# A change to a kernel

A Trainium2 kernel in raw Bass. Each change is traced through the code before it is run; then its result is given, and at the end why.

## The inputs

From the reference program:

~~~python
kernel_name = 'mk_prb_d1_jaxref_r4_38b7f1'
~~~

The reference program's inputs, by name, type and shape:

~~~text
L0_attn_x: float32 [2, 2048, 256]
L0_attn_time_decay: float32 [256]
L0_attn_time_first: float32 [256]
L0_attn_key_w: float32 [256, 256]
L0_attn_value_w: float32 [256, 256]
L0_attn_recep_w: float32 [256, 256]
L0_attn_out_w: float32 [256, 256]
L0_ffn_gate_w: float32 [8, 256]
L0_ffn_gate_b: float32 [8]
L0_ffn_w1: float32 [8, 256, 256]
L0_ffn_b1: float32 [8, 256]
L0_ffn_w3: float32 [8, 256, 256]
L0_ffn_b3: float32 [8, 256]
L0_ffn_w2: float32 [8, 256, 256]
L0_ffn_b2: float32 [8, 256]
L0_ffn_ws1: float32 [512, 256]
L0_ffn_bs1: float32 [512]
L0_ffn_ws3: float32 [512, 256]
L0_ffn_bs3: float32 [512]
L0_ffn_ws2: float32 [256, 512]
L0_ffn_bs2: float32 [256]
~~~

## The kernel

This version passes the check below. Parts that the changes do not touch are left out, as marked.

~~~python
from contextlib import ExitStack
import concourse.bass as bass
from concourse import mybir
F32 = mybir.dt.float32
F32R = mybir.dt.float32r
BF16 = mybir.dt.bfloat16
I32 = mybir.dt.int32
ALU = mybir.AluOpType
ACT = mybir.ActivationFunctionType
AX_X = mybir.AxisListType.X
ds = bass.ds
P = 128
B, T, C = 2, 2048, 256
TOK = B * T
E, TOPK = 8, 2
FF, SF = 256, 512
KC = C // P
KS = SF // P
TIMES = 256
STEP = B * TIMES
NSTEP = T // TIMES
Q = STEP // P
NT = TOK // P
HALF = TIMES // P
# ... lines 25 to 30 stand in the diff
    def __init__(self, u, r, n):
        self.u, self.r, self.n = u, r, n
    def plus(self, d):
        q, r = divmod(self.r + d, self.n)
        return At(self.u + q if q else self.u, r, self.n)
    @property
    def i(self):
        return self.u * self.n + self.r
    def uses(self, bufs):
        assert self.n % bufs == 0
        return self.u * (self.n // bufs) + self.r // bufs
    def buf(self, bufs):
        return self.r % bufs
def at_least(eng, sem, value):
    if isinstance(value, int) and value <= 0:
        return
    eng.wait_ge(sem, value)
def rounds(eng, n, count, body):
    for r in range(n):
        body(At(0, r, n))
    with eng.Fori(1, count // n - 1) as u:
        for r in range(n):
            body(At(u, r, n))
    for r in range(n):
        body(At(count // n - 1, r, n))
class Own:
    def __init__(self, eng, sem):
        self.eng, self.sem, self.n = eng, sem, 0
    def mark(self, ins):
        ins.then_inc(self.sem, 1)
        self.n += 1
    def wait(self):
        self.eng.wait_ge(self.sem, self.n)
    def link(self, ins):
        self.mark(ins)
        self.wait()
class OwnIn:
    def __init__(self, eng, sem, at, per, done=0):
        self.eng, self.sem, self.base, self.per, self.n = eng, sem, at.i * per + done, per, 0
    def mark(self, ins):
        ins.then_inc(self.sem, 1)
        self.n += 1
    def wait(self):
        self.eng.wait_ge(self.sem, self.base + self.n)
    def link(self, ins):
        self.mark(ins)
        self.wait()
    def close(self):
        assert self.n == self.per, (self.n, self.per)
# ... lines 80 to 85 stand in the diff
            return stack.enter_context(nc.sbuf_tensor(name, shape, dt))
        ident = sb("ident", [P, P], F32)
        slots = sb("slots", [P, TOPK, NT], I32)
        gates = sb("gates", [P, TOPK, NT], F32)
        tile_tok = sb("tile_tok", [P, TILES], I32)
        tile_exp = sb("tile_exp", [P, TILES], I32)
        raw_vr = sb("raw_vr", [P, KC, 2 * C], F32)
        raw_o = sb("raw_o", [P, KC, C], F32)
        raw_s13 = sb("raw_s13", [P, KC, 2 * SF], F32)
        raw_s2 = sb("raw_s2", [P, KS, C], F32)
        vec_tf = sb("vec_tf", [P, KC], F32)
        vec_td = sb("vec_td", [P, KC], F32)
# ... lines 98 to 100 left out
        with ExitStack() as experts:
            w_hi = sb("w_hi", [P, E, KC, WALL], F32R, experts)
# ... lines 103 to 123 stand in the diff
            return ctx.enter_context(nc.sbuf_tensor(name, shape, dt))
        def bank(name, shape):
            return ctx.enter_context(nc.psum_tensor(name, shape, F32))
        def sem(name):
            return ctx.enter_context(nc.semaphore(name))
# ... lines 129 to 146 left out
        before = sb("before", [P, P], BF16)
# ... lines 148 to 182 left out
        s_small = sem("s_small")
# ... lines 184 to 212 left out
        with nc.Block() as block:
            @block.sync
            def _(sp):
                def load_x(a):
                    at_least(sp, s_xn, a.i - 1)
                    for b in range(B):
                        sp.dma_start(xin[a.buf(2)][:, b * HALF:(b + 1) * HALF, :],
                                     xv[ds(a.i, 1), :, b, :, :].rearrange("o p h c -> p (o h) c")
                                     ).then_inc(s_xin[a.buf(2)], 16)
                def load_w(a):
                    at_least(sp, s_whi, a.i - 1)
                    at_least(sp, s_wlo, a.i - 1)
                    sp.dma_start(w_raw[a.buf(2)][:], wv[ds(a.i, 1)].rearrange("o p k n -> p (o k) n")
                                 ).then_inc(s_w[a.buf(2)], 16)
                load_x(At(0, 0, 2))
# ... lines 228 to 237 stand in the diff
                        sp.dma_start(xnv[ds(a.i, 1), :, b, :, :].rearrange("o p h c -> p (o h) c"),
                                     xn[a.buf(2)][:, b * HALF:(b + 1) * HALF, :]
                                     ).then_inc(s_xout[a.buf(2)], 16)
                    if more:
                        load_x(a.plus(2))
                    at_least(sp, s_xT, a.i + 1)
# ... lines 244 to 251 stand in the diff
                    step(At(u, 0, 2))
# ... lines 253 to 258 stand in the diff
                sp.dma_start(bias[0:1, :].rearrange("o (p r) -> o p r", p=P), b_hi[:].bitcast(F32)).then_inc(s_bias, 16)
                sp.dma_start(bias[1:2, :].rearrange("o (p r) -> o p r", p=P), b_lo[:].bitcast(F32)).then_inc(s_bias, 16)
                for b in range(2):
                    sp.wait_ge(s_xout[b], NSTEP // 2 * 32)
                    sp.wait_ge(s_Tout[b], NSTEP // 2 * 16)
                sp.wait_ge(s_bias, 32)
            @block.gpsimd
            def _(pool):
# ... lines 267 to 280 left out
                def split(a):
                    pool.wait_ge(s_whi, a.i + 1)
                    nc.gpsimd.tensor_tensor(w_lo[:, ds(a.i, 1)].rearrange("p o k n -> p (o k) n"),
                                            w_raw[a.buf(2)][:],
                                            w_hi[:, ds(a.i, 1)].rearrange("p o k n -> p (o k) n").bitcast(F32),
                                            ALU.subtract).then_inc(s_wlo, 1)
                rounds(pool, 2, E, split)
            @block.scalar
            def _(act):
# ... lines 290 to 292 left out
                def step(a, more=True):
                    if more:
                        root(a.plus(1))
                    act.wait_ge(s_T, a.i + 1)
                    at_least(act, s_Tout[a.buf(2)], a.uses(2) * 16)
                    at_least(act, s_L, a.i - 1)
# ... lines 299 to 304 stand in the diff
                root(At(0, 0, 2))
                step(At(0, 0, 2))
                step(At(0, 1, 2))
                with act.Fori(1, NSTEP // 2 - 1) as u:
                    step(At(u, 0, 2))
                    step(At(u, 1, 2))
                step(At(NSTEP // 2 - 1, 0, 2))
# ... lines 312 to 317 stand in the diff
                    pe.wait_ge(s_xn, a.i + 1)
                    at_least(pe, s_xT, a.i - 1)
                    for k in range(KC):
                        for q in range(Q):
                            mm = nc.tensor.transpose(ps_T[a.buf(2)][k][:, q * P:(q + 1) * P],
                                                     xn[a.buf(2)][:, q, k * P:(k + 1) * P], ident[:])
                    mm.then_inc(s_T, 1)
                def gate(a):
                    pe.wait_ge(s_xT, a.i + 1)
                    at_least(pe, s_Lc, a.i - 1)
                    for q in range(Q):
                        for k in range(KC):
                            mm = nc.tensor.matmul(ps_L[a.buf(2)][:, q, :],
                                                  xT[a.buf(2)][:, k, q * P:(q + 1) * P], gw[:, k, :],
# ... lines 332 to 338 stand in the diff
                turn(At(1, 0, 2))
                gate(At(0, 1, 2))
                turn(At(1, 1, 2))
                gate(At(1, 0, 2))
                with pe.Fori(2, NSTEP // 2) as u:
                    turn(At(u, 0, 2))
# ... lines 345 to 361 left out
            def _(dve):
# ... lines 363 to 373 left out
                def measure(a):
                    own = OwnIn(dve, s_stat, a, PER)
                    dve.wait_ge(s_xin[a.buf(2)], (a.uses(2) + 1) * 32)
                    for q in range(Q):
                        ins = nc.vector.bn_stats(stats[a.buf(2)][:, q, :], xin[a.buf(2)][:, q, :])
                    own.link(ins)
                    dve.sem_inc(s_go, 1)
                    for q in range(Q):
                        ins = nc.vector.bn_aggr(mv[a.buf(2)][:, q, :], stats[a.buf(2)][:, q, :])
# ... lines 383 to 387 left out
                def norm(a):
# ... lines 389 to 394 left out
                    for q in range(Q):
                        ins = nc.vector.tensor_scalar(xn[a.buf(2)][:, q, :], xin[a.buf(2)][:, q, :],
                                                      mv[a.buf(2)][:, q, 0:1], rstd[a.buf(2)][:, q:q + 1],
                                                      ALU.subtract, ALU.mult)
                    ins.then_inc(s_xn, 1)
                def take(a):
                    dve.wait_ge(s_L, a.i + 1)
# ... lines 402 to 408 stand in the diff
                measure(At(0, 0, 2))
# ... lines 410 to 414 left out
                with dve.Fori(1, NSTEP // 2 - 1) as u:
# ... lines 416 to 428 left out
                def wide(ap):
                    return ap[:, :, None].broadcast_to([P, NT, E])
# ... lines 431 to 434 left out
                nc.vector.tensor_tensor(work[:], logits[:], wide(red[:]), ALU.subtract).then_inc(s_shift, 1)
# ... lines 436 to 456 left out
                own.link(nc.vector.tensor_tensor_scan(out=filled[:].rearrange("p e j -> p (e j)"),
                                                      data0=keep[:].rearrange("p e j -> p (e j)"),
                                                      data1=ps_cnt[:, 1, :], initial=0.0,
# ... lines 460 to 465 left out
                own.link(nc.vector.tensor_tensor_scan(out=last[:], data0=ones_f[:, 0:E], data1=ntile[:],
                                                      initial=0.0, op0=ALU.mult, op1=ALU.add))
# ... lines 468 to 481 left out
                for n in range(PAIRS // BATCH):
# ... lines 483 to 495 left out
                    nc.vector.tensor_tensor(hot_tok[n % 2][:], hot_tile[:],
                                            token[:, tj:tj + BATCH][:, :, None].broadcast_to([P, BATCH, TILES]),
                                            ALU.mult).then_inc(s_hot, 1)
                own.link(nc.vector.tensor_tensor(tile_no[:, :, 0:E - 1],
                                                 lane[:, 0:TILES][:, :, None].broadcast_to([P, TILES, E - 1]),
                                                 last[:, None, 0:E - 1].broadcast_to([P, TILES, E - 1]),
                                                 ALU.is_ge))
                own.link(nc.vector.tensor_reduce(tok_f[:], tile_no[:, :, 0:E - 1], AX_X, ALU.add))
                own.link(nc.vector.tensor_copy(tile_exp[:], tok_f[:]))
# ... lines 505 to 511 stand in the diff
        def bank(name, shape):
            return ctx.enter_context(nc.psum_tensor(name, shape, F32))
        def sem(name):
            return ctx.enter_context(nc.semaphore(name))
        NG = 4
        picked = [sb(f"picked{b}", [P, 1], I32) for b in range(NG)]
        xg = [sb(f"xg{b}", [P, C], F32) for b in range(NG)]
# ... lines 519 to 521 left out
        hid = [sb(f"hid{b}", [P, FF], F32) for b in range(2)]
# ... lines 523 to 528 stand in the diff
        ps_y = [bank(f"ps_y{b}", [P, C]) for b in range(2)]
        c_idx = sem("c_idx")
        c_go = sem("c_go")
        c_gath = [sem(f"c_gath{b}") for b in range(NG)]
# ... lines 533 to 541 left out
        c_y = sem("c_y")
# ... lines 543 to 548 stand in the diff
                for dst, src in loads:
                    sp.dma_start(dst, src).then_inc(c_ld, 16)
# ... lines 551 to 557 stand in the diff
            @block.gpsimd
            def _(pool):
                def gather(a):
                    at_least(pool, c_tx, a.i - NG + 1)
                    nc.gpsimd.tensor_copy(picked[a.buf(NG)][:], tile_tok[:, ds(a.i, 1)]).then_inc(c_idx, 1)
                    pool.wait_ge(c_idx, a.i + 1)
                    pool.sem_inc(c_go, 1)
                    pool.indirect_dma_start(
# ... lines 566 to 572 stand in the diff
                    pe.wait_ge(c_gath[a.buf(NG)], (a.uses(NG) + 1) * 16)
                    at_least(pe, c_xlo, a.i - 1)
                    for k in range(KC):
                        mm = nc.tensor.transpose(ps_x[a.buf(2)][:, k, :], xg[a.buf(NG)][:, k * P:(k + 1) * P],
                                                 ident[:])
                    mm.then_inc(c_tx, 1)
# ... lines 579 to 589 left out
                def up(a):
# ... lines 591 to 593 left out
                    three(ps_g[a.buf(2)][:], x_hi[a.buf(2)], x_lo[a.buf(2)], e, slice(0, 2 * FF)).then_inc(c_g, 1)
                def turn_h(a):
                    pe.wait_ge(c_h, a.i + 1)
                    at_least(pe, c_hlo, a.i - 1)
                    for k in range(KC):
                        mm = nc.tensor.transpose(ps_h[a.buf(2)][:, k, :], hid[a.buf(2)][:, k * P:(k + 1) * P],
                                                 ident[:])
                    mm.then_inc(c_th, 1)
                def down(a):
                    e = expert(a)
# ... lines 604 to 620 stand in the diff
                    for r in range(4):
                        tile(At(u, r, 4))
                for r in range(4):
                    tile(At(TILES // 4 - 1, r, 4), left=3 - r)
                down(At(TILES // 4 - 1, 3, 4))
            @block.scalar
            def _(act):
                def cut_x(a):
                    act.wait_ge(c_tx, a.i + 1)
                    at_least(act, c_g, a.i - 1)
                    nc.scalar.activation(x_hi[a.buf(2)][:], ps_x[a.buf(2)][:], ACT.Copy).then_inc(c_xhi, 1)
# ... lines 632 to 639 left out
                def result(a):
# ... lines 641 to 662 stand in the diff
            @block.vector
            def _(dve):
                def cut_x(a):
                    dve.wait_ge(c_xhi, a.i + 1)
                    at_least(dve, c_g, a.i - 1)
                    nc.vector.tensor_tensor(x_lo[a.buf(2)][:], ps_x[a.buf(2)][:], x_hi[a.buf(2)][:].bitcast(F32),
                                            ALU.subtract).then_inc(c_xlo, 1)
                def hidden(a):
                    dve.wait_ge(c_silu, a.i + 1)
                    at_least(dve, c_th, a.i - 1)
                    nc.vector.tensor_tensor(hid[a.buf(2)][:], ps_g[a.buf(2)][:, FF:2 * FF], act1[a.buf(2)][:],
                                            ALU.mult).then_inc(c_h, 1)
                def cut_h(a):
                    dve.wait_ge(c_hhi, a.i + 1)
# ... lines 677 to 699 stand in the diff
            return ctx.enter_context(nc.sbuf_tensor(name, shape, dt))
        def bank(name, shape):
            return ctx.enter_context(nc.psum_tensor(name, shape, F32))
        def sem(name):
            return ctx.enter_context(nc.semaphore(name))
# ... lines 705 to 708 left out
        splits = [(raw_vr, vr_hi, vr_lo), (raw_s13, s13_hi, s13_lo), (raw_o, o_hi, o_lo), (raw_s2, s2_hi, s2_lo)]
        xT = [sb(f"col{b}", [P, KC, STEP], F32) for b in range(2)]
        x_hi = [sb(f"col_hi{b}", [P, KC, STEP], F32R) for b in range(2)]
        x_lo = [sb(f"col_lo{b}", [P, KC, STEP], F32R) for b in range(2)]
# ... lines 713 to 731 stand in the diff
        th = sb("th", [P, KC, B, TIMES], F32)
        rw = sb("rw", [P, KC, B, TIMES], F32)
# ... lines 734 to 752 left out
        b_xb = sem("b_xb")
# ... lines 754 to 766 stand in the diff
        b_shi = sem("b_shi")
        b_slo = sem("b_slo")
# ... lines 769 to 778 stand in the diff
            body(At(0, 1, 2), False, 2)
            with eng.Fori(1, NSTEP // 2 - 1) as u:
# ... lines 781 to 784 left out
        with nc.Block() as block:
            @block.sync
            def _(sp):
                def load_cols(a):
                    at_least(sp, b_xhi, a.i - 1)
                    at_least(sp, b_xlo, a.i - 1)
                    sp.dma_start(xT[a.buf(2)][:].rearrange("p k n -> p (k n)"),
                                 xT_d[:, ds(a.i, 1), :].rearrange("p o n -> p (o n)")).then_inc(b_xT[a.buf(2)], 16)
                def load_rows(a):
                    at_least(sp, b_ost[a.buf(2)], a.uses(2) * 32)
                    for b in range(B):
# ... lines 796 to 808 stand in the diff
                                     res[a.buf(2)][:, b * HALF:(b + 1) * HALF, :]).then_inc(b_ost[a.buf(2)], 16)
                    if left > 1:
                        load_rows(a.plus(2))
                steps(sp, step)
                for b in range(2):
                    sp.wait_ge(b_ost[b], NSTEP // 2 * 32)
            @block.gpsimd
            def _(pool):
                def gather(a):
                    at_least(pool, b_fin, a.i * Q - Q)
                    nc.gpsimd.tensor_copy(picked[a.buf(2)][:], slots[:, :, ds(a.i * Q, Q)]).then_inc(b_idx, 1)
                    pool.wait_ge(b_idx, a.i + 1)
                    pool.sem_inc(b_go, 1)
                    for k in range(TOPK):
                        for q in range(Q):
                            pool.indirect_dma_start(
                                out=yg[a.buf(2)][:, k, q, :], out_offset=None, in_=y_d[:, :],
                                in_offset=bass.IndirectOffsetOnAxis(ap=picked[a.buf(2)][:, k, q:q + 1], axis=0)
                            ).then_inc(b_gath[a.buf(2)], 16)
                def cut(a):
                    pool.wait_ge(b_xhi, a.i + 1)
                    at_least(pool, b_z, a.i * KS - KS)
                    nc.gpsimd.tensor_tensor(x_lo[a.buf(2)][:], xT[a.buf(2)][:], x_hi[a.buf(2)][:].bitcast(F32),
                                            ALU.subtract).then_inc(b_xlo, 1)
                def bias(a):
                    pool.wait_ge(b_res[a.buf(2)], (a.uses(2) + 1) * 32)
                    nc.gpsimd.tensor_tensor(res[a.buf(2)][:], res[a.buf(2)][:],
                                            row_b2[:, None, :].broadcast_to([P, Q, C]), ALU.add).then_inc(b_xb, 1)
# ... lines 837 to 844 left out
            def _(pe):
                def three(out, w_hi, w_lo, x_hi, x_lo, start, stop):
                    nc.tensor.matmul(out, w_hi, x_hi, start=start, stop=False)
                    nc.tensor.matmul(out, w_hi, x_lo, start=False, stop=False)
                    return nc.tensor.matmul(out, w_lo, x_hi, start=False, stop=stop)
                def columns(out, hi, lo, n0, xh, xl):
# ... lines 851 to 853 left out
# ... lines 854 to 860 stand in the diff
# ... lines 861 to 901 left out
            def _(act):
                def cut_x(a):
# ... lines 904 to 914 stand in the diff
                    nc.scalar.activation(th[:].rearrange("p k b t -> p k (b t)"), ps_r[:], ACT.Tanh, scale=0.5
# ... lines 916 to 930 left out
                def step(a, first, left):
                    receive(a)
# ... lines 933 to 940 stand in the diff
# ... lines 941 to 943 left out
# ... lines 944 to 1009 stand in the diff
                    at_least(dve, b_ahi, a.i)
                    nc.vector.scalar_tensor_tensor(
                        out=rw[:].rearrange("p k b t -> p (k b t)"), in0=th[:].rearrange("p k b t -> p (k b t)"),
                        scalar=1.0, in1=part_a[:].rearrange("p k b t -> p (k b t)"), op0=ALU.add, op1=ALU.mult
                    ).then_inc(b_rw, 1)
                def sum_up(a):
                    buf = a.buf(2)
                    dve.wait_ge(b_xb, a.i + 1)
                    dve.wait_ge(b_gath[buf], (a.uses(2) + 1) * 16 * TOPK * Q)
                    own = OwnIn(dve, b_slot, a, TOPK)
                    for k in range(TOPK):
                        for q in range(Q):
                            ins = nc.vector.scalar_tensor_tensor(
# ... lines 1023 to 1031 left out
                def cut_a(a):
                    dve.wait_ge(b_ahi, a.i + 1)
                    nc.vector.tensor_tensor(a_lo[:], rw[:].rearrange("p k b t -> p k (b t)"), a_hi[:].bitcast(F32),
                                            ALU.subtract).then_inc(b_alo, 1)
                def hidden(a, m):
# ... lines 1037 to 1039 left out
                    nc.vector.scalar_tensor_tensor(out=hid[m % 2][:], in0=ps_w[m % 2 * 2 + 1][:],
                                                   scalar=vec_b3[:, m:m + 1], in1=act1[m % 2][:],
                                                   op0=ALU.add, op1=ALU.mult).then_inc(b_h, 1)
                def cut_s(a, m):
                    dve.wait_ge(b_shi, a.i * KS + m + 1)
                    nc.vector.tensor_tensor(s_lo[:, m, :], hid[m % 2][:], s_hi[:, m, :].bitcast(F32), ALU.subtract
                                            ).then_inc(b_slo, 1)
                def step(a, first, left):
                    time_mix(a)
# ... lines 1049 to 1075 stand in the diff
def kernel(**inputs):
# ... lines 1077 to 1110 left out
~~~

## The check

Each version is built for the chip and then run in the instruction-level simulator with its race detector on. The run must end, and the outputs must be finite and agree with the reference within bounds. A version can fail by a data race, a semaphore race, a deadlock, NaN or inf, wrong values, a read of memory that it has not written, or a refusal by the build. The simulator fills memory that was never written with NaN and refuses most reads of bytes that still belong to an earlier tile.

## Change 1, to the kernel above

~~~diff
--- before.py
+++ after.py
@@ -25,6 +25,8 @@
 WALL = 2 * FF + C
 TILES = -(-(TOK * TOPK // P + E - 1) // 4) * 4
 EPS = 1e-5
+PIECE = 128
+NPIECE = T // PIECE
 PAIRS = TOPK * NT
 BATCH = 8
 class At:
@@ -80,6 +82,7 @@
 def build(nc, x, decay, first, wvr, wo, gate_w, gate_b, w_all, b_all, ws13, bs1, bs3, ws2, bs2, out):
     xn_d = nc.dram_tensor("xn_rows", (TOK, C), F32, kind="Internal").ap()
     xT_d = nc.dram_tensor("xn_columns", (P, NSTEP, KC * STEP), F32, kind="Internal").ap()
+    tab_d = nc.dram_tensor("mix_tables", (T // PIECE, P, 4, KC, PIECE), F32, kind="Internal").ap()
     y_d = nc.dram_tensor("expert_rows", (TILES * P, C), F32, kind="Internal").ap()
     with ExitStack() as kept:
         def sb(name, shape, dt, stack=kept):
@@ -103,21 +106,19 @@
             w_lo = sb("w_lo", [P, E, KC, WALL], F32R, experts)
             bias_hl = sb("bias_hl", [2, E, WALL], F32R, experts)
             ones2 = sb("ones2", [2, P], F32R, experts)
-            route(nc, x, gate_w, gate_b, w_all, b_all, xn_d, xT_d, ident, slots, gates, tile_tok,
+            route(nc, x, first, decay, vec_tf, vec_td, gate_w, gate_b, w_all, b_all, xn_d, xT_d, ident, slots, gates, tile_tok,
                   tile_exp, w_hi, w_lo, bias_hl, ones2, raw_s13)
-            run_experts(nc, xn_d, y_d, ident, tile_tok, tile_exp, w_hi, w_lo, bias_hl, ones2,
+            run_experts(nc, xn_d, y_d, tab_d, vec_tf, vec_td, ident, tile_tok, tile_exp, w_hi, w_lo, bias_hl, ones2,
                         [(raw_vr[:], wvr.rearrange("(k p) n -> p k n", p=P)),
                          (raw_o[:], wo.rearrange("(k p) n -> p k n", p=P)),
                          (raw_s13[:], ws13.rearrange("(k p) n -> p k n", p=P)),
                          (raw_s2[:], ws2.rearrange("(k p) n -> p k n", p=P)),
-                         (vec_tf[:], first),
-                         (vec_td[:], decay),
                          (vec_b1[:], bs1),
                          (vec_b3[:], bs3),
                          (row_b2[:], bs2.rearrange("(a n) -> a n", a=1).broadcast_to([P, C]))])
-        mix(nc, x, xT_d, y_d, out, slots, gates, raw_vr, raw_o, raw_s13, raw_s2, vec_tf, vec_td,
+        mix(nc, x, xT_d, y_d, tab_d, out, slots, gates, raw_vr, raw_o, raw_s13, raw_s2,
             vec_b1, vec_b3, row_b2)
-def route(nc, x, gate_w, gate_b, w_all, b_all, xn_d, xT_d, ident, slots, gates, tile_tok,
+def route(nc, x, first, decay, vec_tf, vec_td, gate_w, gate_b, w_all, b_all, xn_d, xT_d, ident, slots, gates, tile_tok,
           tile_exp, w_hi, w_lo, bias_hl, ones2, spare):
     with ExitStack() as ctx:
         def sb(name, shape, dt):
@@ -228,10 +229,10 @@
                 sp.dma_start(gw[:], gate_w).then_inc(s_small, 16)
                 sp.dma_start(gb[:], gate_b.rearrange("(a n) -> a n", a=1).broadcast_to([P, E])
                              ).then_inc(s_small, 16)
+                sp.dma_start(vec_tf[:], first).then_inc(s_small, 16)
+                sp.dma_start(vec_td[:], decay).then_inc(s_small, 16)
                 sp.dma_start(b_raw[:], b_all.rearrange("(p r) -> p r", p=P)).then_inc(s_small, 16)
                 load_x(At(0, 1, 2))
-                load_w(At(0, 0, 2))
-                load_w(At(0, 1, 2))
                 def step(a, more=True):
                     at_least(sp, s_xn, a.i + 1)
                     for b in range(B):
@@ -244,8 +245,6 @@
                     sp.dma_start(xT_d[:, ds(a.i, 1), :].rearrange("p o n -> p (o n)"),
                                  xT[a.buf(2)][:].rearrange("p k n -> p (k n)")
                                  ).then_inc(s_Tout[a.buf(2)], 16)
-                    if more:
-                        load_w(a.plus(2))
                 step(At(0, 0, 2))
                 step(At(0, 1, 2))
                 with sp.Fori(1, NSTEP // 2 - 1) as u:
@@ -253,6 +252,7 @@
                     step(At(u, 1, 2))
                 step(At(NSTEP // 2 - 1, 0, 2), False)
                 step(At(NSTEP // 2 - 1, 1, 2), False)
+                rounds(sp, 2, E, load_w)
                 sp.wait_ge(s_bhi, 1)
                 sp.wait_ge(s_blo, 1)
                 bias = bias_hl[:].rearrange("h e n -> h (e n)").bitcast(F32)
@@ -299,6 +299,7 @@
                     nc.scalar.activation(xT[a.buf(2)][:, 0, :], ps_T[a.buf(2)][0][:], ACT.Copy)
                     nc.scalar.activation(xT[a.buf(2)][:, 1, :], ps_T[a.buf(2)][1][:], ACT.Copy
                                          ).then_inc(s_xT, 1)
+                def split(a):
                     act.wait_ge(s_w[a.buf(2)], (a.uses(2) + 1) * 16)
                     nc.scalar.activation(w_hi[:, ds(a.i, 1)].rearrange("p o k n -> p (o k) n"),
                                          w_raw[a.buf(2)][:], ACT.Copy).then_inc(s_whi, 1)
@@ -312,6 +313,7 @@
                 step(At(NSTEP // 2 - 1, 1, 2), False)
                 act.wait_ge(s_shift, 1)
                 nc.scalar.activation(score[:], work[:], ACT.Exp).then_inc(s_exp, 1)
+                rounds(act, 2, E, split)
             @block.tensor
             def _(pe):
                 def turn(a):
@@ -332,7 +334,7 @@
                                                   start=(k == 0), stop=(k == KC - 1))
                     mm.then_inc(s_L, 1)
                 pe.wait_ge(s_const, 5)
-                pe.wait_ge(s_small, 48)
+                pe.wait_ge(s_small, 80)
                 turn(At(0, 0, 2))
                 turn(At(0, 1, 2))
                 gate(At(0, 0, 2))
@@ -402,7 +404,7 @@
                     nc.vector.tensor_tensor(logits[:, ds(a.i * Q, Q), :], ps_L[a.buf(2)][:],
                                             gb[:, None, :].broadcast_to([P, Q, E]), ALU.add
                                             ).then_inc(s_Lc, 1)
-                dve.wait_ge(s_small, 48)
+                dve.wait_ge(s_small, 80)
                 nc.vector.tensor_copy(b_hi[:], b_raw[:]).then_inc(s_bhi, 1)
                 dve.wait_ge(s_bhi, 1)
                 nc.vector.tensor_tensor(b_lo[:], b_raw[:], b_hi[:].bitcast(F32), ALU.subtract).then_inc(s_blo, 1)
@@ -505,7 +507,7 @@
                 dve.wait_ge(s_hotmm, PAIRS // BATCH)
                 nc.vector.tensor_scalar(tile_tok[:], ps_tok[:], 0.0, float(TOK - 1), ALU.max, ALU.min
                                         ).then_inc(s_tok, 1)
-def run_experts(nc, xn_d, y_d, ident, tile_tok, tile_exp, w_hi, w_lo, bias_hl, ones2, loads):
+def run_experts(nc, xn_d, y_d, tab_d, vec_tf, vec_td, ident, tile_tok, tile_exp, w_hi, w_lo, bias_hl, ones2, loads):
     with ExitStack() as ctx:
         def sb(name, shape, dt):
             return ctx.enter_context(nc.sbuf_tensor(name, shape, dt))
@@ -523,6 +525,16 @@
         h_hi = [sb(f"h_hi{b}", [P, KC, P], F32R) for b in range(2)]
         h_lo = [sb(f"h_lo{b}", [P, KC, P], F32R) for b in range(2)]
         y = [sb(f"y{b}", [P, C], F32) for b in range(2)]
+        s_p = sb("s_p", [P, KC, PIECE + 1], F32)
+        s_b = sb("s_b", [P, KC, PIECE + 1], F32)
+        grow = sb("grow", [P, KC], F32)
+        zero = sb("zero", [P, 1], F32)
+        low = sb("low", [P, 2, KC, PIECE], F32)
+        high = sb("high", [P, 2, KC, PIECE], F32)
+        decays = sb("decays", [P, 2, 2, KC, PIECE], F32)
+        den = sb("den", [P, KC, PIECE], F32)
+        rden = sb("rden", [P, KC, PIECE], F32)
+        coef = sb("coef", [P, 2, KC, PIECE], F32)
         ps_x = [bank(f"ps_x{b}", [P, KC, P]) for b in range(2)]
         ps_g = [bank(f"ps_g{b}", [P, 2 * FF]) for b in range(2)]
         ps_h = [bank(f"ps_h{b}", [P, KC, P]) for b in range(2)]
@@ -543,6 +555,19 @@
         c_yc = sem("c_yc")
         c_yst = [sem(f"c_yst{b}") for b in range(2)]
         c_ld = sem("c_ld")
+        t_own = sem("t_own")
+        t_pool = sem("t_pool")
+        t_dif = sem("t_dif")
+        t_high = sem("t_high")
+        t_carry = sem("t_carry")
+        t_lh = sem("t_lh")
+        t_exp = sem("t_exp")
+        t_bb = sem("t_bb")
+        t_den = sem("t_den")
+        t_rec = sem("t_rec")
+        t_coef = sem("t_coef")
+        t_est = sem("t_est")
+        t_cst = sem("t_cst")
         with nc.Block() as block:
             @block.sync
             def _(sp):
@@ -551,7 +576,25 @@
                 def store(a):
                     sp.wait_ge(c_yc, a.i + 1)
                     sp.dma_start(y_d[ds(a.i * P, P), :], y[a.buf(2)][:]).then_inc(c_yst[a.buf(2)], 16)
-                rounds(sp, 4, TILES, store)
+                def store_table(v, kinds, src, sem_):
+                    sp.dma_start(tab_d[ds(v, 1), :, kinds].rearrange("o p n k t -> p (o n) (k t)"),
+                                 src.rearrange("p n k t -> p n (k t)")).then_inc(sem_, 16)
+                for r in range(4):
+                    store(At(0, r, 4))
+                with sp.Fori(1, TILES // 4 - 1) as u:
+                    v = u - 1
+                    store(At(u, 0, 4))
+                    sp.wait_ge(t_exp, u)
+                    store_table(v, slice(0, 2), decays[:, 1], t_est)
+                    store(At(u, 1, 4))
+                    store(At(u, 2, 4))
+                    store(At(u, 3, 4))
+                    sp.wait_ge(t_coef, u)
+                    store_table(v, slice(2, 4), coef[:], t_cst)
+                for r in range(4):
+                    store(At(TILES // 4 - 1, r, 4))
+                sp.wait_ge(t_est, NPIECE * 16)
+                sp.wait_ge(t_cst, NPIECE * 16)
                 for b in range(2):
                     sp.wait_ge(c_yst[b], TILES // 2 * 16)
                 sp.wait_ge(c_ld, 16 * len(loads))
@@ -566,7 +609,34 @@
                         out=xg[a.buf(NG)][:], out_offset=None, in_=xn_d[:, :],
                         in_offset=bass.IndirectOffsetOnAxis(ap=picked[a.buf(NG)][:, 0:1], axis=0)
                     ).then_inc(c_gath[a.buf(NG)], 16)
-                rounds(pool, NG, TILES, gather)
+                def denominator(u):
+                    own = OwnIn(pool, t_pool, At(u - 1, 0, 1), 2)
+                    pool.wait_ge(t_bb, u)
+                    own.link(nc.gpsimd.tensor_tensor(den[:], decays[:, 0, 0], s_b[:, :, 0:PIECE], ALU.mult))
+                    own.link(nc.gpsimd.tensor_tensor(den[:], den[:], decays[:, 0, 1], ALU.add))
+                    own.close()
+                    pool.sem_inc(c_go, 1)
+                    nc.gpsimd.tensor_scalar(den[:], den[:], 1e-6, 2.0, ALU.add, ALU.mult).then_inc(t_den, 1)
+                def factors(u):
+                    pool.wait_ge(t_rec, u)
+                    if not isinstance(u, int) or u > 1:
+                        pool.wait_ge(t_cst, u * 16 - 16)
+                    nc.gpsimd.tensor_tensor(coef[:], decays[:, 0], rden[:, None].broadcast_to([P, 2, KC, PIECE]),
+                                            ALU.mult).then_inc(t_coef, 1)
+                def turn(u):
+                    for r in range(4):
+                        gather(At(u, r, 4))
+                        if r == 2:
+                            denominator(u)
+                        if r == 3:
+                            factors(u)
+                for r in range(4):
+                    gather(At(0, r, 4))
+                turn(1)
+                with pool.Fori(2, TILES // 4 - 1) as u:
+                    turn(u)
+                for r in range(4):
+                    gather(At(TILES // 4 - 1, r, 4))
             @block.tensor
             def _(pe):
                 def turn_x(a):
@@ -604,17 +674,18 @@
                     pe.wait_ge(c_hlo, a.i + 1)
                     at_least(pe, c_yc, a.i - 1)
                     three(ps_y[a.buf(2)][:], h_hi[a.buf(2)], h_lo[a.buf(2)], e, slice(2 * FF, WALL)).then_inc(c_y, 1)
-                def tile(a, first=False, left=2):
+                def tile(a, first=False, left=3):
                     if left > 0:
                         up(a.plus(1))
                     turn_h(a)
-                    if left > 1:
-                        turn_x(a.plus(2))
+                    if left > 2:
+                        turn_x(a.plus(3))
                     if not first:
                         down(a.plus(-1))
                 turn_x(At(0, 0, 4))
                 turn_x(At(0, 1, 4))
                 up(At(0, 0, 4))
+                turn_x(At(0, 2, 4))
                 for r in range(4):
                     tile(At(0, r, 4), first=(r == 0))
                 with pe.Fori(1, TILES // 4 - 1) as u:
@@ -641,22 +712,35 @@
                     act.wait_ge(c_y, a.i + 1)
                     at_least(act, c_yst[a.buf(2)], a.uses(2) * 16)
                     nc.scalar.activation(y[a.buf(2)][:], ps_y[a.buf(2)][:], ACT.Copy).then_inc(c_yc, 1)
-                def tile(a, first=False, left=2):
+                def tile(a, first=False, left=3):
                     if left > 0:
                         silu(a.plus(1))
                     cut_h(a)
-                    if left > 1:
-                        cut_x(a.plus(2))
+                    if left > 2:
+                        cut_x(a.plus(3))
                     if not first:
                         result(a.plus(-1))
                 cut_x(At(0, 0, 4))
                 cut_x(At(0, 1, 4))
                 silu(At(0, 0, 4))
+                cut_x(At(0, 2, 4))
+                def exps(u):
+                    act.wait_ge(t_lh, u)
+                    if not isinstance(u, int) or u > 1:
+                        act.wait_ge(t_est, u * 16 - 16)
+                        act.wait_ge(t_coef, u - 1)
+                    nc.scalar.activation(decays[:, :, 0], high[:], ACT.Exp, scale=-1.0)
+                    nc.scalar.activation(decays[:, :, 1], low[:], ACT.Exp).then_inc(t_exp, 1)
+                def turn(u):
+                    for r in range(4):
+                        tile(At(u, r, 4))
+                        if r == 0:
+                            exps(u)
                 for r in range(4):
                     tile(At(0, r, 4), first=(r == 0))
-                with act.Fori(1, TILES // 4 - 1) as u:
-                    for r in range(4):
-                        tile(At(u, r, 4))
+                turn(1)
+                with act.Fori(2, TILES // 4 - 1) as u:
+                    turn(u)
                 for r in range(4):
                     tile(At(TILES // 4 - 1, r, 4), left=3 - r)
                 result(At(TILES // 4 - 1, 3, 4))
@@ -677,23 +761,74 @@
                     at_least(dve, c_y, a.i - 1)
                     nc.vector.tensor_tensor(h_lo[a.buf(2)][:], ps_h[a.buf(2)][:], h_hi[a.buf(2)][:].bitcast(F32),
                                             ALU.subtract).then_inc(c_hlo, 1)
-                def tile(a, left=2):
+                def tile(a, left=3):
                     if left > 0:
                         hidden(a.plus(1))
                     cut_h(a)
-                    if left > 1:
-                        cut_x(a.plus(2))
+                    if left > 2:
+                        cut_x(a.plus(3))
+                def differences(u):
+                    own = OwnIn(dve, t_own, At(u, 0, 1), 2)
+                    if isinstance(u, int) and u == 0:
+                        own.n += 1
+                    else:
+                        own.link(nc.vector.tensor_copy(s_p[:, :, 0:1], s_p[:, :, PIECE:PIECE + 1]))
+                    for c in range(KC):
+                        ins = nc.vector.tensor_tensor_scan(out=s_p[:, c, 1:PIECE + 1],
+                                                           data0=grow[:, c:c + 1].broadcast_to([P, PIECE]),
+                                                           data1=zero[:].broadcast_to([P, PIECE]),
+                                                           initial=s_p[:, c, 0:1], op0=ALU.add, op1=ALU.add)
+                    own.link(ins)
+                    own.close()
+                    for n, vec in enumerate((vec_tf, vec_td)):
+                        for c in range(KC):
+                            ins = nc.vector.scalar_tensor_tensor(out=low[:, n, c, :], in0=s_p[:, c, 0:PIECE],
+                                                                 scalar=vec[:, c:c + 1], in1=s_p[:, c, 0:PIECE],
+                                                                 op0=ALU.add, op1=ALU.subtract)
+                    ins.then_inc(t_dif, 1)
+                def halves(u):
+                    dve.wait_ge(t_dif, u)
+                    nc.vector.tensor_scalar(high[:], low[:], 0.0, None, ALU.max).then_inc(t_high, 1)
+                    dve.wait_ge(t_high, u)
+                    nc.vector.tensor_scalar(low[:], low[:], 0.0, None, ALU.min).then_inc(t_lh, 1)
+                def scan_b(u):
+                    dve.wait_ge(t_exp, u)
+                    if not isinstance(u, int) or u > 1:
+                        dve.wait_ge(t_den, u - 1)
+                        nc.vector.tensor_copy(s_b[:, :, 0:1], s_b[:, :, PIECE:PIECE + 1]).then_inc(t_carry, 1)
+                        dve.wait_ge(t_carry, u)
+                    for c in range(KC):
+                        ins = nc.vector.tensor_tensor_scan(out=s_b[:, c, 1:PIECE + 1], data0=decays[:, 1, 0, c, :],
+                                                           data1=decays[:, 1, 1, c, :], initial=s_b[:, c, 0:1],
+                                                           op0=ALU.mult, op1=ALU.add)
+                    ins.then_inc(t_bb, 1)
+                def invert(u):
+                    dve.wait_ge(t_den, u)
+                    nc.vector.reciprocal(rden[:], den[:]).then_inc(t_rec, 1)
+                def turn(u):
+                    after = (halves, scan_b, differences, invert)
+                    for r in range(4):
+                        tile(At(u, r, 4))
+                        after[r](u)
+                nc.vector.memset(zero[:], 0.0)
+                nc.vector.memset(s_b[:, :, 0:1], 0.0)
+                nc.vector.memset(s_p[:, :, 0:1], -10000.0)
+                nc.vector.tensor_scalar(grow[:], vec_td[:], 0.0, None, ALU.max).then_inc(t_own, 1)
+                dve.wait_ge(t_own, 1)
+                nc.vector.sem_inc(t_carry, 1)
                 cut_x(At(0, 0, 4))
                 cut_x(At(0, 1, 4))
                 hidden(At(0, 0, 4))
+                cut_x(At(0, 2, 4))
                 for r in range(4):
                     tile(At(0, r, 4))
-                with dve.Fori(1, TILES // 4 - 1) as u:
-                    for r in range(4):
-                        tile(At(u, r, 4))
+                differences(0)
+                turn(1)
+                with dve.Fori(2, TILES // 4 - 1) as u:
+                    turn(u)
                 for r in range(4):
                     tile(At(TILES // 4 - 1, r, 4), left=3 - r)
-def mix(nc, x, xT_d, y_d, out, slots, gates, raw_vr, raw_o, raw_s13, raw_s2, vec_tf, vec_td,
+def mix(nc, x, xT_d, y_d, tab_d, out, slots, gates, raw_vr, raw_o, raw_s13, raw_s2,
         vec_b1, vec_b3, row_b2):
     with ExitStack() as ctx:
         def sb(name, shape, dt):
@@ -713,19 +848,8 @@
         res = [sb(f"res{b}", [P, Q, C], F32) for b in range(2)]
         yg = [sb(f"yg{b}", [P, TOPK, Q, C], F32) for b in range(2)]
         picked = [sb(f"rows{b}", [P, TOPK, Q], I32) for b in range(2)]
-        NA, NB = KC * B, KC
-        state = sb("state", [P, NA + 2 * NB, TIMES + 1], F32)
-        sa = state[:, 0:NA, :]
-        s_b = state[:, NA:NA + NB, :]
-        s_p = state[:, NA + NB:NA + 2 * NB, :]
-        grow = sb("grow", [P, KC], F32)
-        zero = sb("zero", [P, 1], F32)
-        low = sb("low", [P, 2, KC, TIMES], F32)
-        high = sb("high", [P, 2, KC, TIMES], F32)
-        decays = sb("decays", [P, 2, 2, KC, TIMES], F32)
-        den = sb("den", [P, KC, TIMES], F32)
-        rden = sb("rden", [P, KC, TIMES], F32)
-        coef = sb("coef", [P, 2, KC, TIMES], F32)
+        sa = sb("sa", [P, KC * B, TIMES + 1], F32)
+        table = [sb(f"table{b}", [P, 4, KC, TIMES], F32) for b in range(2)]
         fed = sb("fed", [P, KC, B, TIMES], F32)
         part_a = sb("part_a", [P, KC, B, TIMES], F32)
         part_v = sb("part_v", [P, KC, B, TIMES], F32)
@@ -754,13 +878,10 @@
         b_v = sem("b_v")
         b_r = sem("b_r")
         b_tanh = sem("b_tanh")
-        b_used = sem("b_used")
-        b_vread = sem("b_vread")
         b_rw = sem("b_rw")
         b_ahi = sem("b_ahi")
         b_alo = sem("b_alo")
-        b_t1 = sem("b_t1")
-        b_exp = sem("b_exp")
+        b_tab = [sem(f"b_tab{b}") for b in range(2)]
         b_z = sem("b_z")
         b_silu = sem("b_silu")
         b_h = sem("b_h")
@@ -769,10 +890,10 @@
         b_o = sem("b_o")
         b_fin = sem("b_fin")
         b_a = sem("b_a")
-        b_t = sem("b_t")
-        b_f = sem("b_f")
+        b_slot = sem("b_slot")
         xv = x.rearrange("b (i h p) c -> i p b h c", h=HALF, p=P)
         ov = out.rearrange("b (i h p) c -> i p b h c", h=HALF, p=P)
+        MIX = 6
         LAST = At(NSTEP // 2 - 1, 1, 2)
         def steps(eng, body):
             body(At(0, 0, 2), True, 2)
@@ -796,13 +917,23 @@
                         sp.dma_start(res[a.buf(2)][:, b * HALF:(b + 1) * HALF, :],
                                      xv[ds(a.i, 1), :, b, :, :].rearrange("o p h c -> p (o h) c")
                                      ).then_inc(b_res[a.buf(2)], 16)
+                def load_table(a):
+                    at_least(sp, b_a, a.i * MIX - MIX)
+                    for h in range(TIMES // PIECE):
+                        sp.dma_start(
+                            table[a.buf(2)][:, :, :, h * PIECE:(h + 1) * PIECE].rearrange("p n k t -> p (n k) t"),
+                            tab_d[ds(a.i * (TIMES // PIECE) + h, 1)].rearrange("o p n k t -> p (o n k) t")
+                        ).then_inc(b_tab[a.buf(2)], 16)
                 load_cols(At(0, 0, 2))
+                load_table(At(0, 0, 2))
                 load_cols(At(0, 1, 2))
+                load_table(At(0, 1, 2))
                 load_rows(At(0, 0, 2))
                 load_rows(At(0, 1, 2))
                 def step(a, first, left):
                     if left > 1:
                         load_cols(a.plus(2))
+                        load_table(a.plus(2))
                     sp.wait_ge(b_fin, a.i * Q + Q)
                     for b in range(B):
                         sp.dma_start(ov[ds(a.i, 1), :, b, :, :].rearrange("o p h c -> p (o h) c"),
@@ -854,7 +985,7 @@
                     return mm
                 def values(a):
                     pe.wait_ge(b_xlo, a.i + 1)
-                    at_least(pe, b_vread, a.i)
+                    at_least(pe, b_a, a.i * MIX)
                     for m in range(KC):
                         mm = columns(ps_v[:, m, :], vr_hi, vr_lo, m * P, x_hi[a.buf(2)], x_lo[a.buf(2)])
                     mm.then_inc(b_v, 1)
@@ -904,11 +1035,6 @@
                     act.wait_ge(b_xT[a.buf(2)], (a.uses(2) + 1) * 16)
                     at_least(act, b_z, a.i * KS - KS)
                     nc.scalar.activation(x_hi[a.buf(2)][:], xT[a.buf(2)][:], ACT.Copy).then_inc(b_xhi, 1)
-                def exps(a):
-                    act.wait_ge(b_t1, a.i + 1)
-                    at_least(act, b_used, a.i)
-                    nc.scalar.activation(decays[:, 0], high[:], ACT.Exp, scale=-1.0)
-                    nc.scalar.activation(decays[:, 1], low[:], ACT.Exp).then_inc(b_exp, 1)
                 def receive(a):
                     act.wait_ge(b_r, a.i + 1)
                     at_least(act, b_rw, a.i)
@@ -933,8 +1059,6 @@
                     if left > 0:
                         cut_x(a.plus(1))
                     cut_a(a)
-                    if left > 0:
-                        exps(a.plus(1))
                     silu(a, 0)
                     silu(a, 1)
                     for m in range(KS):
@@ -944,66 +1068,30 @@
                 cut_x(At(0, 0, 2))
                 for raw, hi, lo in splits:
                     nc.scalar.activation(hi[:], raw[:], ACT.Copy).then_inc(b_whi, 1)
-                exps(At(0, 0, 2))
                 steps(act, step)
             @block.vector
             def _(dve):
-                def differences(a, first=False):
-                    own = OwnIn(dve, b_t, a, 9)
-                    if first:
-                        own.n += 1
-                    else:
-                        own.link(nc.vector.tensor_copy(state[:, :, 0:1], state[:, :, TIMES:TIMES + 1]))
-                    for c in range(KC):
-                        ins = nc.vector.tensor_tensor_scan(out=s_p[:, c, 1:TIMES + 1],
-                                                           data0=grow[:, c:c + 1].broadcast_to([P, TIMES]),
-                                                           data1=zero[:].broadcast_to([P, TIMES]),
-                                                           initial=s_p[:, c, 0:1], op0=ALU.add, op1=ALU.add)
-                    own.link(ins)
-                    for n, v in enumerate((vec_tf, vec_td)):
-                        for c in range(KC):
-                            ins = nc.vector.scalar_tensor_tensor(out=low[:, n, c, :], in0=s_p[:, c, 0:TIMES],
-                                                                 scalar=v[:, c:c + 1], in1=s_p[:, c, 0:TIMES],
-                                                                 op0=ALU.add, op1=ALU.subtract)
-                    own.link(ins)
-                    own.link(nc.vector.tensor_scalar(high[:], low[:], 0.0, None, ALU.max))
-                    nc.vector.tensor_scalar(low[:], low[:], 0.0, None, ALU.min).then_inc(b_t1, 1)
-                    return own
-                def factors(a, own):
-                    dve.wait_ge(b_exp, a.i + 1)
-                    for c in range(KC):
-                        ins = nc.vector.tensor_tensor_scan(out=s_b[:, c, 1:TIMES + 1], data0=decays[:, 0, 1, c, :],
-                                                           data1=decays[:, 1, 1, c, :], initial=s_b[:, c, 0:1],
-                                                           op0=ALU.mult, op1=ALU.add)
-                    own.link(ins)
-                    own.link(nc.vector.tensor_tensor(den[:], decays[:, 0, 0], s_b[:, :, 0:TIMES], ALU.mult))
-                    own.link(nc.vector.tensor_tensor(den[:], den[:], decays[:, 1, 0], ALU.add))
-                    own.link(nc.vector.tensor_scalar(den[:], den[:], 1e-6, 2.0, ALU.add, ALU.mult))
-                    own.link(nc.vector.reciprocal(rden[:], den[:]))
-                    own.close()
-                    for n in range(2):
-                        ins = nc.vector.tensor_tensor(coef[:, n], decays[:, n, 0], rden[:], ALU.mult)
-                    ins.then_inc(b_f, 1)
                 def wide(ap):
                     return ap[:, :, None, :].broadcast_to([P, KC, B, TIMES])
                 def time_mix(a):
-                    own = OwnIn(dve, b_a, a, 3)
+                    own = OwnIn(dve, b_a, a, MIX)
+                    tab = table[a.buf(2)]
                     v = ps_v[:].rearrange("p k (b t) -> p k b t", b=B)
                     dve.wait_ge(b_v, a.i + 1)
-                    dve.wait_ge(b_f, a.i + 1)
-                    own.mark(nc.vector.tensor_tensor(fed[:], v, wide(decays[:, 1, 1]), ALU.mult))
-                    nc.vector.tensor_tensor(part_v[:], v, wide(coef[:, 1]), ALU.mult).then_inc(b_vread, 1)
+                    dve.wait_ge(b_tab[a.buf(2)], (a.uses(2) + 1) * 32)
+                    own.mark(nc.vector.tensor_tensor(fed[:], v, wide(tab[:, 1]), ALU.mult))
+                    own.mark(nc.vector.tensor_tensor(part_v[:], v, wide(tab[:, 3]), ALU.mult))
                     own.wait()
                     for c in range(KC):
                         for b in range(B):
                             ins = nc.vector.tensor_tensor_scan(
-                                out=sa[:, c * B + b, 1:TIMES + 1], data0=decays[:, 0, 1, c, :], data1=fed[:, c, b, :],
+                                out=sa[:, c * B + b, 1:TIMES + 1], data0=tab[:, 0, c, :], data1=fed[:, c, b, :],
                                 initial=sa[:, c * B + b, 0:1], op0=ALU.mult, op1=ALU.add)
-                    ins.then_inc(b_used, 1)
-                    dve.wait_ge(b_used, a.i + 1)
+                    own.link(ins)
                     own.link(nc.vector.tensor_tensor(
-                        part_a[:], sa[:, :, 0:TIMES].rearrange("p (k b) t -> p k b t", k=KC), wide(coef[:, 0]),
+                        part_a[:], sa[:, :, 0:TIMES].rearrange("p (k b) t -> p k b t", k=KC), wide(tab[:, 2]),
                         ALU.mult))
+                    own.mark(nc.vector.tensor_copy(sa[:, :, 0:1], sa[:, :, TIMES:TIMES + 1]))
                     own.link(nc.vector.tensor_tensor(part_a[:], part_a[:], part_v[:], ALU.add))
                     own.close()
                     dve.wait_ge(b_tanh, a.i + 1)
@@ -1049,27 +1137,16 @@
                     if not first:
                         sum_up(a.plus(-1))
                     cut_a(a)
-                    if left > 0:
-                        own = differences(a.plus(1))
                     hidden(a, 0)
                     hidden(a, 1)
                     for m in range(KS):
                         cut_s(a, m)
                         if m + 2 < KS:
                             hidden(a, m + 2)
-                    if left > 0:
-                        factors(a.plus(1), own)
-                b_slot = sem("b_slot")
-                nc.vector.memset(zero[:], 0.0)
-                nc.vector.memset(state[:, 0:NA + NB, 0:1], 0.0)
-                nc.vector.memset(s_p[:, :, 0:1], -10000.0)
-                nc.vector.tensor_scalar(grow[:], vec_td[:], 0.0, None, ALU.max).then_inc(b_t, 1)
-                dve.wait_ge(b_t, 1)
-                first_own = differences(At(0, 0, 2), True)
+                nc.vector.memset(sa[:, :, 0:1], 0.0)
                 for n, (raw, hi, lo) in enumerate(splits):
                     dve.wait_ge(b_whi, n + 1)
                     nc.vector.tensor_tensor(lo[:], raw[:], hi[:].bitcast(F32), ALU.subtract).then_inc(b_wlo, 1)
-                factors(At(0, 0, 2), first_own)
                 steps(dve, step)
                 sum_up(LAST)
 _OUT = (B, T, C)
~~~

### Trace

1. Hunks in order.
 - Constants PIECE=128, NPIECE=2048/128=16.
 - DRAM `tab_d` (16, P, 4, KC, 128); `vec_tf`/`vec_td` loads move from the expert list to route.
 - Route sync: two more loads on `s_small`; `load_w` leaves the step and becomes `rounds(sp, 2, E, load_w)`.
 - Route scalar: the weight split moves to `rounds(act, 2, E, split)` after the Exp. Waits on `s_small` go 48 to 80.
 - Experts: new SBUF `s_p`, `s_b`, `grow`, `zero`, `low`, `high`, `decays`, `den`, `rden`, `coef`; new semaphores `t_*`.
 - Experts sync: table stores. Pool: `denominator`, `factors` between gathers. PE, scalar, vector: `a.plus(2)` becomes `a.plus(3)` for `turn_x`/`cut_x`. Scalar gains `exps`; vector gains `halves, scan_b, differences, invert`.
 - Mix: state work removed; `sa`, `table[2]`, `b_tab`, `load_table`; `b_a` counts 6 per step; `b_slot` moves up.

2. `s_small`. Printed loads: `gw`, `gb`, `vec_tf`, `vec_td`, `b_raw`, five times 16 = 80, which both printed waits ask for. The full sum is needed, so partial completions of several DMAs cannot mislead. Closed. `vec_td` is first read in the experts by `tensor_scalar(grow[:], vec_td[:], ...)`, after route's vector stream waited for 80.

3. Weight path in route. `load_w(0)` and `load_w(1)` have no wait. `load_w(2)` waits `s_whi` >= 1 and `s_wlo` >= 1; scalar `split(0)` waits `s_w[0]` >= 16, pool `split(0)` waits `s_whi` >= 1. Scalar reaches its splits only after `s_shift`, which needs the router logits. Does sync block those? The sync steps all precede `rounds(sp, 2, E, load_w)`, so the logits do not depend on weights. Count: E=8, `rounds` covers 0, 1, then u=1..2, then 6 and 7. No cycle in the printed lines.

4. Piece count. TILES = ceil((64+7)/4)*4 = 72, so TILES//4 = 18. Vector, scalar and pool run `turn(1)` and u=2..16, sixteen turns. Sync runs u=1..16 with v=0..15. The final waits `NPIECE * 16` = 256 match sixteen stores on each semaphore.

5. Table contents. `decays[:, :, 0]` = exp(-high), `decays[:, :, 1]` = exp(low), with the second dimension n = first, decay. The scan uses `decays[:, 1, 0]` and `decays[:, 1, 1]`, formerly `[0,1]` and `[1,1]` in the swapped layout: the same quantities. `den` uses `[0,0]` and `[0,1]`, likewise. Kinds 0,1 are the decay pair and 2,3 are `coef`; mix takes `tab[:, 0]` for the scan, 1 for `fed`, 2 for `part_a`, 3 for `part_v`. The mapping holds.

6. Vector `t_own`. The grow op gives 1; `differences(0)` starts with n=1, its scan makes 2 and waits 2. `differences(1)`: base 2, copy 3, scan 4. Consistent. `low` is rewritten by `differences(u)` after `scan_b(u)` waited `t_exp` >= u, so scalar has finished reading it. `halves(u)` waits `t_dif` >= u, given by `differences(u-1)`. Closed.

7. `s_b` carry. `scan_b(2)` waits `t_den` >= 1, copies the column (`t_carry` 1 to 2), waits 2, scans. Pool's reads of `s_b` in turn 1 are finished because `t_den` comes after both linked ops. Scalar `exps(u)` overwrites `decays` after `t_est` >= 16(u-1) and `t_coef` >= u-1. The data orders hold.

8. Does the pool stream, which now waits on vector, still feed the deeper lookahead? Pool runs `gather` 0, 1, 2, 3, then `turn(1)`: `gather(4)`, `gather(5)`, `gather(6)`, then `denominator(1)`. The gathers wait `c_tx` >= a.i-3: 1, 2, 3 for 4, 5, 6, which PE supplies with its first transposes. So the pool reaches `pool.wait_ge(t_bb, u)` with u=1, having gathered tiles 0 to 6. Its next items are `gather(7)` and `factors(1)`; tile 8 is only gathered in turn 2.

9. Who gives `t_bb` = 1? `scan_b(1)`, placed by `after = (halves, scan_b, differences, invert)` behind r=1, so after `tile(At(1, 1, 4))`, tile 5. That call has the default `left=3`, so `if left > 2: cut_x(a.plus(3))` runs. `At(1,1,4).plus(3)`: divmod(4, 4) = (1, 0), giving At(2, 0, 4), index 8. Vector must finish `cut_x(8)` before `scan_b(1)`. Even the call before, `tile(At(1, 0, 4))`, needs `cut_x(7)`.

10. The needs are followed back.
 - Vector `cut_x(7)`: `dve.wait_ge(c_xhi, a.i + 1)`, that is 8.
 - Scalar `cut_x(7)`: `act.wait_ge(c_tx, a.i + 1)`, 8.
 - PE `turn_x(7)`: `pe.wait_ge(c_gath[a.buf(NG)], (a.uses(NG) + 1) * 16)`, buffer 3, uses 1, value 32.
 - `c_gath[3]` has 16, from `gather(3)`. The second 16 comes from `gather(7)`, which stands in the pool program after `denominator(1)`.
 
 So the blockage is already met at tile 7: pool waits for `t_bb`, `t_bb` waits for vector's `cut_x(7)`, and that waits for `gather(7)`.

11. Could anything break this circle? `t_bb` has one increment site, `ins.then_inc(t_bb, 1)` in `scan_b`, called only from `turn`; there is no call before `turn(1)`. `c_gath[3]` is incremented only in `gather`. A gather cannot pass the wait, which sits in the pool's own program order: the Trainium skill's DMA page says a semaphore wait happens on the issuing sequencer before dispatch. Could vector pass its wait? Its queue is strict FIFO, and `scan_b` follows the wait in program order. PE cannot transpose tile 7 early, because its wait names the gathered buffer. Slack from NG=4 does not help either, since the cycle is in issue order and not in free buffers. The circle is closed for every timing.

12. Would the old lookahead have differed? With `plus(2)`, tile 5 would ask for `cut_x(7)`, still behind `denominator(1)`, so the placement fails either way; no printed line gathers earlier.

13. Remaining places. Mix `b_a`: fed, `part_v`, scan, `part_a`, carry copy, sum = 6 = MIX. `load_table(2)` waits `b_a` >= 6, the end of step 0's use of buffer 0. `b_tab` receives two DMAs, 32 per use. Expert SBUF growth is about 14 KiB per partition. Weights and biases hold about 120 KiB, the kept tensors about 21 and the expert buffers about 18, in all well under the 208 KiB usable.

14. Weighing. The route phase shows no fault in its printed lines, and the table arithmetic is consistent. The first fault met is in the expert block around tile 7: pool at `wait_ge(t_bb, 1)`, vector at `wait_ge(c_xhi, 8)`, scalar at `c_tx` 8 or earlier, PE at `c_gath[3]` 32 or earlier. It holds on every schedule, so the run is expected to stop without finishing.

Verdict before the run: it deadlocks (chance of passing: 3 in 100).

### Result

The version deadlocked.

~~~text
DeadlockException: Deadlock detected!
simulate(): machine quiescent with 7 timeline(s) still parked — deadlock:
  Core 0: ACT waits for PE, PE waits for PL, PL waits for DVE, DVE waits for ACT.
  The program has branches, so an instruction said to be still to come may never run.
  Core 0: ACT is stuck at I-2442 (EventSemaphore, just before kernel.py:702): c_tx (Sem139) is 7 and must be >= 8. PE I-1657 (Matmult, kernel.py:646) would add 1, but comes 2 instructions after I-1655, where PE is stuck; 4 more instructions would add to it.
  Core 0: PE is stuck at I-1655 (EventSemaphore, just before kernel.py:646): c_gath3 (Sem138) is 16 and must be >= 32. PL I-1099 (DMACopy, kernel.py:608) would add 16, but comes 7 instructions after I-1087, where PL is stuck; 2 more instructions would add to it.
  Core 0: PL is stuck at I-1087 (TensorTensor, kernel.py:615): t_bb (Sem160) is 0 and must be >= 1. DVE I-2714 (TensorScalarPtr, kernel.py:801) would add 1, but comes 11 instructions after I-2697, where DVE is stuck; 1 more instruction would add to it.
  Core 0: DVE is stuck at I-2697 (EventSemaphore, just before kernel.py:752): c_xhi (Sem140) is 7 and must be >= 8. ACT I-2443 (Activation, kernel.py:702) would add 1, but comes 1 instruction after I-2442, where ACT is stuck; 8 more instructions would add to it.
  Core 0: SP is stuck at I-962 (DMACopy, kernel.py:578): c_yc (Sem149) is 3 and must be >= 4. ACT I-2446 (Activation, kernel.py:714) would add 1, but comes 3 instructions after I-2442, where ACT is stuck; 12 more instructions would add to it.
~~~

## Trying a fix

Step 10 found this circle: ACT's `c_tx` 7 of 8, PE's `c_gath3` 16 of 32, PL's `t_bb` 0 of 1 and DVE's `c_xhi` 7 of 8. With the other engines' programs kept as they are, a repair must issue `gather(4u+4)` before `denominator(u)` and `gather(4u+6)` before `factors(u)`; shifting the pool's gathers one turn ahead supplies both.

~~~diff
--- before.py
+++ after.py
@@ -626,5 +626,5 @@
                 def turn(u):
                     for r in range(4):
-                        gather(At(u, r, 4))
+                        gather(At(u, r, 4).plus(4))
                         if r == 2:
                             denominator(u)
@@ -633,9 +633,9 @@
                 for r in range(4):
                     gather(At(0, r, 4))
+                for r in range(4):
+                    gather(At(1, r, 4))
                 turn(1)
                 with pool.Fori(2, TILES // 4 - 1) as u:
                     turn(u)
-                for r in range(4):
-                    gather(At(TILES // 4 - 1, r, 4))
             @block.tensor
             def _(pe):
~~~

Gathers 0 to 7 come first and sixteen turns give 8 to 71, so all 72 remain in order. `denominator(u)` now follows `gather(4u+6)`, whose `c_tx` of 4u+3 comes from PE's tile 4u-1, before `scan_b(u)` is due. `factors(u)` follows `gather(4u+7)`, and `exps(u+1)` needs only vector work through tile 4u+3. No buffer or semaphore is added. The remaining risk is the mix phase, which the deadlock kept from running and which rests partly on left-out lines. Chance of passing: 85 in 100.

The patched version passed the check.

The pass confirms the gather order, and in the simulator the mix phase; the version was not run on a chip. The patch cures the fault and gives up no part of the change. It adds a little order: `denominator(u)` could already follow `gather(4u+4)`, under `r == 0`. One claim of the forecast is false: `exps(u+1)` also runs `act.wait_ge(t_lh, u)` for u+1, and `halves(u+1)` follows vector tile 4u+4.

## Why change 1 failed

The code gives the rule: an engine must not wait, in its own program order, on something that needs one of its later instructions. Before the change the pool's expert program was `rounds(pool, NG, TILES, gather)`, which held no wait on the vector engine's table work. A chip would hang too, since the Trainium skill's page on debugging hangs names unsatisfiable semaphore waits as a cause (not run).

The trace in hindsight. The forecast was right; steps 8 to 10 decided it and hold. Step 8 quotes `factors(1)` but does not follow its own wait: `invert(1)` comes after `cut_x(10)`, so with `gather(7)` and `gather(8)` alone moved ahead of `denominator(1)`, `factors(1)` would have blocked next. The SBUF total in step 13 rests partly on left-out declarations; the new buffers recount to 14,364 bytes. The result settles that the build accepted the kernel and that the run got through route into the experts. The pass of the patched version settles, for the simulator, the mix counts.

To carry over. When side work is put between the prefetches of an in-order engine, take the highest tile that the awaited engine, or any engine it waits on, must have consumed before the signal, lookahead included. Check that the waiting engine has issued the prefetch of that tile before each such wait.
